# A change to a kernel

A Trainium2 kernel in raw Bass. Each change is traced through the code before it is run; then its result is given, and at the end why.

## The kernel

This version passes the check below. Parts that the changes do not touch are left out, as marked.

~~~python
from contextlib import ExitStack
import concourse.bass as bass
from concourse import mybir
F32 = mybir.dt.float32
F32R = mybir.dt.float32r
I32 = mybir.dt.int32
ACT = mybir.ActivationFunctionType
ALU = mybir.AluOpType
AXIS_X = mybir.AxisListType.X
P = 128
BANK = 512
HEADS = 16
EPS = 1e-5
RSQRT_SEED = 0x5F3759DF
HOISTED = 2
MISC_BANKS = (6, 7, 2)
SCORE_BANKS = (0, 1)
VALUE_BANKS = (3, 4, 5)
LAST_BANKS = (4, 5, 2, 6, 0, 1)
LAST_X1T_BANKS = (0, 3)
LAST_DOWN_BANKS = (3, 7)
# ... lines 22 to 28 stand in the diff
ACT_FIRST = "Ta C0 C1 E2 O0 X XH E3 C2 WO C3 Tb E0 O1 E1 Y1".split()
POOL_FIRST = "P2 Ta X P3 WO B Tb P0 P1 XS2".split()
ACT_FILLS = "Y1".split()
PE_FIRST = "T0 S2 T1 X1T S3 V0 XT G0 G1 T2 G2 G3 S0 T3 G4 G5 V1 S1 D0 O0 O1 D1".split()
DVE_FIRST = "M2 LN Z2 X1 M3 O0 H0 Z3 H1 H2 H3 M0 H4 O1 Z0 H5 M1 Y0 R0 Z1 R1 AG".split()
PE_END = "O0.7 O1.7 G5.7 p0 p1 xa xb wu g0 q0 q1 g1 g2 g3 g4 g5 d0 d1 m0 m1 e0 e1".split()
PE_IN_PIECES = "D0.7 D1.7".split()
ACT_END = ("E3.7 t0.7 t1.7 t2.7 h0.7 C2.7 t3.7 h1.7 C3.7 h2.7 t4.7 h3.7 O1.7 h4.7 xa t5.7 xb h5.7 "
           "t0.8 t1.8 h0.8 t2.8 h1.8 t3.8 h2.8 t4.8 h3.8 t5.8 h4.8 h5.8").split()
DVE_END = ("Z3.7 H0.7 H1.7 H2.7 H3.7 H4.7 O1.7 R0.7 na0 na1 na2 na3 na4 na5 na6 na7 na8 R1.7 nb0 na9 nb1 na10 nb2 na11 nb3 "
           "nb4 nb5 nb6 nb7 nb8 nb9 nb10 nb11 lb xa H5.7 xb H0.8 Y0.7 H1.8 Y1.7 H2.8 H3.8 H4.8 H5.8 Y0.8 Y1.8").split()
POOL_END = "P3.7 h0.7 h1.7 B.7 h2.7 h3.7 h4.7 la h5.7 h0.8 h1.8 h2.8 h3.8 h4.8 h5.8".split()
PE_START = "v0 XT v1 v2 v3 S0 v4 FL S1 v5 v6 v7 v8 v9".split()
ACT_START = "Ta X XH v0 v1 v2 v3 Tb v4 E0 v5 TG E1 v6 v7 v8 v9".split()
DVE_START = "LN B0 B1 B2 BC M0 BR s4 M1 Z0 Z1 s5 s6 s7 BI".split()
POOL_START = "XS F0 F1 F2 VZ Ta X Tb RZ P0 P1".split()
ACT_TS = "0 1 3 5 7 8 10 12 14".split()
T_BANKS_FIRST = (0, 2, 6)
T_BANKS = (4, 2, 6, 0)
STATS_AFTER = "k2 w0 w1 k3 k4 w2 t2 t3".split()
V_BANKS = (4, 5, None, 3, 7, 4, 5, 4, 3, None)
# ... lines 50 to 53 left out
KEYS_WHOLE = 64
QUANT = 1.0 / 127.0
def xattn_ffn_kernel(nc, x, ctx_in, ln_gamma, ln_beta, w_q, w_kv, w_out, b_out, gate,
                     w_gate, w_up, w_down, out):
    B, S, D = x.shape
    K = ctx_in.shape[1]
    INNER = w_q.shape[1]
    DH = INNER // HEADS
    HID = w_gate.shape[0]
    DC = D // P
    NT = S // P
    IC = INNER // P
    FC = HID // P
    HK = HEADS * K
    HG = HEADS // 2
    HB = HG // 2
    CR = B * K
    RC = (CR + P - 1) // P
    HALF = B // 2
    HC = HALF * K
    SCALE = DH ** -0.5
    NU = 2 * NT
    GK = HG * K
    BK = HB * K
    Q = NT * P
    WP = 4
    WK_AT = (0, 1, 2, 4, 6, IC)
    VS = 4
    LN_STEPS = 2 + 9
    X_STEPS = 4 + 12
    HALVES = 2
# ... lines 85 to 95 stand in the diff
    ctx_rows = ctx_in.rearrange("b k d -> (b k) d")
    v_scratch = nc.dram_tensor("v_scratch", (CR, INNER), F32, kind="Internal").ap()
    whole, weights_in, parts_in, before_loop = ExitStack(), ExitStack(), ExitStack(), ExitStack()
    with whole:
        def sem(name):
            return whole.enter_context(nc.semaphore(name))
        def sb(name, shape, dt=F32, where=whole):
            return where.enter_context(nc.sbuf_tensor(name, shape, dt))
        wo_hi = sb("wo_hi", [P, IC, D], F32R)
        wo_lo = sb("wo_lo", [P, IC, D], F32R)
        wv_hi = wo_hi[:].rearrange("p i d -> p (i d)").rearrange("p (c n) -> p c n", c=DC)
        wv_lo = wo_lo[:].rearrange("p i d -> p (i d)").rearrange("p (c n) -> p c n", c=DC)
        ident = sb("ident", [P, P])
# ... lines 109 to 111 left out
        bias = sb("bias", [P, D])
# ... lines 113 to 119 left out
        x_ln = sb("x_ln", [P, NT, D])
        x_hat = sb("x_hat", [P, NT, D])
        with weights_in:
            wv_raw = sb("wv_raw", [P, DC, INNER], where=weights_in)
            with ExitStack() as until_t:
                wqt_hi = sb("wqt_hi", [P, IC, D], F32R, where=until_t)
            wo_raw = sb("wo_raw", [P, IC, D], where=weights_in)
            stats1 = sb("stats1", [P, 2, 6], where=weights_in)
            mv1 = sb("mv1", [P, B * NT, 2], where=weights_in)
            var1 = sb("var1", [P, B * NT], where=weights_in)
            half1 = sb("half1", [P, B * NT], where=weights_in)
            tmp1 = sb("tmp1", [P, B * NT], where=weights_in)
        wg = sb("wg", [P, DC, HID], F32R)
        wu = sb("wu", [P, DC, HID], F32R)
        wd = sb("wd", [P, FC, D], F32R)
        with parts_in:
            ctx_raw = sb("ctx_raw", [P, RC, D], where=parts_in)
            wk_raw = sb("wk_raw", [P, DC, INNER], where=parts_in)
            wk_hi = sb("wk_hi", [P, DC, INNER], F32R, where=parts_in)
            wk_lo = sb("wk_lo", [P, DC, INNER], F32R, where=parts_in)
            wq_raw = sb("wq_raw", [P, DC, INNER], where=parts_in)
        t_all = sb("t_all", [P, DC, B, HK])
        with before_loop:
            wqt_lo = sb("wqt_lo", [P, IC, D], F32R, where=before_loop)
            kt_hi = sb("kt_hi", [P, IC, CR], F32R, where=before_loop)
            kt_lo = sb("kt_lo", [P, IC, CR], F32R, where=before_loop)
            sb("gap", [P, 160 + 2 * IC * D], where=before_loop)
            wg_raw = sb("wg_raw", [P, FC, D], where=before_loop)
            wu_raw = sb("wu_raw", [P, FC, D], where=before_loop)
            wd_raw = sb("wd_raw", [P, DC, HID], where=before_loop)
            ct_hi = sb("ct_hi", [P, DC, CR], F32R, where=before_loop)
            ct_lo = sb("ct_lo", [P, DC, CR], F32R, where=before_loop)
        t_hi = sb("t_hi", [P, DC, HK], F32R)
        t_lo = sb("t_lo", [P, DC, HK], F32R)
        xn = sb("xn", [P, DC, Q])
        xn_hi = sb("xn_hi", [P, DC, Q], F32R)
        xn_lo = sb("xn_lo", [P, DC, Q], F32R)
        probs = sb("probs", [P, NU, GK])
# ... lines 158 to 170 stand in the diff
            wu_t = sb("wu_t", [P, DC, HID], where=raw_read)
            wd_t = sb("wd_t", [P, FC, D], where=raw_read)
        h_hi = sb("h_hi", [P, FC, Q], F32R)
        h_lo = sb("h_lo", [P, FC, Q], F32R)
        x1_hat = sb("x1_hat", [P, NT, D])
        x2_hi = sb("x2_hi", [P, DC, Q], F32R)
        x2_lo = sb("x2_lo", [P, DC, Q], F32R)
        with ExitStack() as v_made:
            sb("slot", [P, NT, D], where=v_made)
            wg_t = sb("wg_t", [P, DC, HID], where=v_made)
        stream = sb("stream", [P, 2, NT, D])
        tanh_g = sb("tanh_g", [P, 2, Q])
        hid = sb("hid", [P, 2, Q])
        stats = sb("stats", [P, NT, 6])
        mv = sb("mv", [P, NT, 2])
        var_eps = sb("var_eps", [P, NT])
        rstd = sb("rstd", [P, NT])
        tmp = sb("tmp", [P, NT])
        spare = sb("spare", [P, 1])
        ps = whole.enter_context(nc.psum_tensor("ps", [P, 8, BANK], F32))
        ps_p = ps[:, 4:6, :]
        s_in = {n: sem(f"in_{n}") for n in "wq wv wo wg wu wd small".split()}
        s_ctx = [sem("in_ctx_first"), sem("in_ctx_rest")]
        s_wk = [sem(f"in_wk_{i}") for i in range(WP)]
        s_xs = [sem(f"x_for_stats_{i}") for i in range(4)]
        s_vrow = [sem(f"v_rows_{r}_stored") for r in range(RC)]
        s_ident0, s_ident = sem("ident_zeroed"), sem("ident_ready")
        s_job = sem("job_done")
# ... lines 199 to 210 left out
        xln_in, xres_in, v_in, y_out = sem("xln_in"), sem("xres_in"), sem("v_in"), sem("y_out")
        scores_done, pv_done = sem("scores_done"), sem("pv_done")
        pt_done, pt_rest_done = sem("pt_done"), sem("pt_rest_done")
# ... lines 214 to 227 left out
        probs_done, rest_done = sem("probs_whole_done"), sem("probs_rest_done")
        tlo_done, hlo_done = sem("tlo_done"), sem("hlo_done")
        xres_biased, xnlo_done = sem("xres_biased"), sem("xnlo_done")
        shared = [n for n in PE_ORDER if n in ("X1T", "XT", "V0", "V1", "G0", "G1", "G2", "G3", "G4", "G5", "D0", "D1", "O0", "O1")]
        bank = {n: MISC_BANKS[i % len(MISC_BANKS)] for i, n in enumerate(shared)}
        def last_user(b, name):
            at = shared.index(name) - len(MISC_BANKS)
            while at >= 0:
                n, k = shared[at], int(shared[at][1]) if shared[at][1].isdigit() else 0
# ... lines 237 to 257 left out
        def wait(eng, s, value):
            if isinstance(value, int) and value <= 0:
                return
            eng.wait_ge(s, value)
# ... lines 262 to 268 left out
        last_v = len(jobs) - 1
# ... lines 270 to 274 left out
        def banks_of(n):
# ... lines 276 to 278 left out
            if j[0] == "k":
                at = 2 * ((j[1] + 1) % 3) if j[1] > 0 else 6
                return [at, at + 1]
            if j[0] == "wq":
                return [6 + j[1] % 2]
            if j[0] == "t":
                m = n - first_t
                at = T_BANKS_FIRST[m] if m < len(T_BANKS_FIRST) else T_BANKS[m % len(T_BANKS)]
                return [at, at + 1]
            if j[0] == "v":
                at = V_BANKS[n - first_v]
                return [other if at is None else at]
# ... lines 291 to 294 left out
        act_t = {first_t + i for i in range(4 * IC) if str(i % 16) in ACT_TS}
# ... lines 296 to 303 left out
        holder, before = {}, []
# ... lines 305 to 316 left out
        def score_bank(b, u, r):
            return SCORE_BANKS[(2 * NU * b + 2 * u + r) % len(SCORE_BANKS)]
        def last(b):
            return isinstance(b, int) and b == B
        def hid_of(b, f):
            return t_all[:, 0, f, 0:Q] if last(b) else hid[:, f % 2, :]
        def tanh_of(b, f):
            return t_all[:, 1, f, 0:Q] if last(b) else tanh_g[:, f % 2, :]
        def gate_up_psum(b, f):
            if last(b):
                return ps[:, LAST_BANKS[f], :]
            return ps[:, FORMER_GATE_BANK if b == B - 1 and f == FC - 1 else bank[f"G{f}"], :]
        def value_bank(g, j):
            return bank[f"V{g}"] if j == 0 else VALUE_BANKS[j - 1]
# ... lines 331 to 336 stand in the diff
            return slice(t * P, (t + 1) * P)
        def down_psum(b, t):
            if last(b):
                return ps[:, LAST_DOWN_BANKS[t], 0:D]
            return ps[:, FORMER_DOWN_BANK if b == B - 1 and t == 0 else bank[f"D{t}"], 0:D]
        def x1t_psum(t):
            return ps[:, LAST_X1T_BANKS[t], 0:DC * P].rearrange("p (c q) -> p c q", c=DC)
        def rows(r):
            return min(P, CR - r * P)
        def psum_of(n):
            j, b = jobs[n], banks_of(n)[0]
            if j[0] == "ctx":
                return ps[:, b, 0:DC * P].rearrange("p (c r) -> p c r", c=DC)[:, :, 0:rows(j[1])]
            if j[0] == "v":
                return ps[0:rows(j[1]), b, :]
            if j[0] == "k":
                return ps[:, b:b + 2, 0:HC]
            if j[0] == "t":
                return ps[:, b:b + 2, 0:HC].rearrange("p e (b k) -> p e b k", k=K)
            return ps[:, b, :].rearrange("p (c r) -> p c r", c=2)
        def v_slot(r):
            return r if r < VS else VS - 2
        def target(n):
# ... lines 360 to 368 left out
            return t_all[:, j[3], j[2] * HALF:(j[2] + 1) * HALF,
                         2 * j[1] * K:2 * (j[1] + 1) * K].rearrange("p b (e k) -> p e b k", e=2)
        def parts(n):
            j = jobs[n]
            if j[0] == "ctx":
                cols = slice(j[1] * P, j[1] * P + rows(j[1]))
# ... lines 375 to 378 left out
            pairs = slice(2 * j[1], 2 * j[1] + 2)
            return [(psum_of(n), wqt_hi[:, pairs, :], wqt_lo[:, pairs, :])]
        def rsqrt(step, r, v, half, tmp):
            tt = nc.gpsimd.tensor_tensor
            n = v.shape[1]
            step(tt(half, v, consts[:, 1, 0:n], ALU.mult))
            step(nc.gpsimd.tensor_scalar(r.bitcast(I32), v.bitcast(I32), -0.5, RSQRT_SEED, ALU.mult, ALU.add))
            for _ in range(3):
                step(tt(tmp, r, r, ALU.mult))
# ... lines 388 to 407 left out
        def body(order, stages, b, now=True, ffn=True, nxt=True, later=()):
            for name in order:
# ... lines 410 to 416 left out
                if part == "ffn" and ffn:
                    fn(b, *args)
                if part == "ffn" and not ffn and "fill" in stages:
                    stages["fill"](name)
                if part == "next" and nxt:
# ... lines 422 to 428 left out
        block = whole.enter_context(nc.Block())
        @block.sync
        def _(sp):
            def weights_in_place(i):
                if i == 1:
                    sp.wait_ge(s_wol, 1)
                if i == 2:
                    sp.wait_ge(s_ln, 2 * X_STEPS)
                for f in range(FC // 2):
                    evacuated(sp, first_f + i * FC // 2 + f)
                sp.dma_start((wg, wu, wd)[i][:].bitcast(F32), (wg_t, wu_t, wd_t)[i][:]).then_inc(s_wf[i], 16)
            def load_res(b):
                if isinstance(b, int) and b == 0:
                    sp.wait_ge(s_job, last_v + 1)
                if isinstance(b, int) and b == 1:
                    sp.wait_ge(s_wf[0], 16)
                if not (isinstance(b, int) and b < 2):
                    sp.wait_ge(y_out, 16 * (b - 1))
                sp.dma_start(residual_of(b), x_dram[:, b]).then_inc(xres_in, 16)
            def load_ln(n):
                if n < B:
                    sp.wait_ge(xhat_done, NT * n)
                    sp.dma_start(x_ln[:], x_dram[:, n]).then_inc(xln_in, 16)
            def store(b):
                if last(b):
                    for t in range(NT):
                        sp.wait_ge(y_done, NT * (b - 1) + t + 1)
                        sp.dma_start(out_dram[:, b - 1, t], residual_of(b, 1)[:, t]).then_inc(y_out, 16)
                    return
                sp.wait_ge(y_done, NT * b)
                sp.dma_start(out_dram[:, b - 1], residual_of(b, 1)).then_inc(y_out, 16)
            def load_v_whole(n):
                if isinstance(n, int) and n == 1:
                    weights_in_place(0)
                    weights_in_place(1)
                    for s in s_vrow:
                        sp.wait_ge(s, 16)
                if isinstance(n, int) and n == 0:
# ... lines 467 to 488 stand in the diff
            for i in range(WP):
                cols = slice(i * INNER // WP, (i + 1) * INNER // WP)
                sp.dma_start(wk_raw[:, :, cols], w_kv_rows[:, :, cols]).then_inc(s_wk[i], 16)
                if i == 0:
                    sp.dma_start(ctx_raw[:, CTX_FIRST:RC - 1, :], whole_rows[:, CTX_FIRST:RC - 1, :]).then_inc(s_ctx[1], 16)
                    sp.dma_start(ctx_raw[0:rows(RC - 1), RC - 1, :], ctx_rows[(RC - 1) * P:CR, :]).then_inc(s_ctx[1], 16)
            sp.dma_start(wq_raw[:], w_q.rearrange("(c p) n -> p c n", p=P)).then_inc(s_in["wq"], 16)
            def load_room(b):
                sp.dma_start(x_room(b), x_dram[:, b]).then_inc(s_xs[(b - 1) % 4], 16)
            sp.dma_start(x_ln[:], x_dram[:, 0]).then_inc(xln_in, 16)
            for b in range(1, FIRST_X):
                load_room(b)
            sp.dma_start(wv_raw[:], w_kv_rows[:, :, INNER:2 * INNER]).then_inc(s_in["wv"], 16)
            for name, raw, w in (("wg", wg_raw, w_gate), ("wu", wu_raw, w_up), ("wd", wd_raw, w_down)):
                sp.dma_start(raw[:].bitcast(I32), w.rearrange("(r p) n -> p r n", p=P)).then_inc(s_in[name], 16)
            load_room(4)
            sp.dma_start(gamma[:], ln_gamma.rearrange("(c p) -> p c", p=P),
                          allow_slow_non_contiguous=True).then_inc(s_in["small"], 16)
            sp.dma_start(beta[:], ln_beta.rearrange("(c p) -> p c", p=P),
                          allow_slow_non_contiguous=True).then_inc(s_in["small"], 16)
            sp.dma_start(tgate[:], gate.rearrange("(a n) -> a n", a=1).to_broadcast([P, 1])).then_inc(s_in["small"], 16)
            sp.dma_start(bias[:], b_out.rearrange("(a n) -> a n", a=1).to_broadcast([P, D])).then_inc(s_in["small"], 16)
            for b in range(5, B):
# ... lines 512 to 523 stand in the diff
                for n in range(2):
                    evacuated(sp, first_v + 2 * r + n)
                sp.dma_start(v_scratch[r * P:r * P + rows(r), :],
                             v_out[0:rows(r), v_slot(r), :]).then_inc(s_vrow[r], 16)
                if r == 0:
                    load_wo(1)
# ... lines 530 to 541 stand in the diff
            other_rounds(SP_ORDER, stages)
            body(SP_ORDER, stages, B, now=False, nxt=False)
            sp.wait_ge(y_out, 16 * (B - 1 + NT))
        @block.tensor
        def _(pe):
            mm = nc.tensor.matmul
            def first_keys(o, ws):
                pe.wait_ge(s_wkh, 1)
                for n2 in range(2):
                    cols = slice(n2 * HC, (n2 + 1) * HC)
                    rows_read = (HC - 1) // P if n2 == 0 else RC - 1
                    pe.wait_ge(s_act, by_act[rows_read])
                    for c in range(DC):
                        mm(o[:, n2, :], wk_hi[:, c, ws], ct_hi[:, c, cols], start=c == 0, stop=False)
                    if n2 == 0:
                        pe.wait_ge(s_wkl, 1)
                    for c in range(DC):
                        mm(o[:, n2, :], wk_lo[:, c, ws], ct_hi[:, c, cols], start=False, stop=False)
            def last_of_first_keys(o, ws):
                for n2 in range(2):
                    cols = slice(n2 * HC, (n2 + 1) * HC)
                    pe.wait_ge(s_dve, by_dve[(HC - 1) // P if n2 == 0 else RC - 1])
                    for c in range(DC):
                        ins = mm(o[:, n2, :], wk_hi[:, c, ws], ct_lo[:, c, cols], start=False, stop=c == DC - 1)
                return ins
            def job(n):
# ... lines 568 to 575 left out
                if kind == "ctx":
# ... lines 577 to 579 left out
                    for c in range(DC):
                        ins = nc.tensor.transpose(o[:, c, :], ctx_raw[0:m, j[1], c * P:(c + 1) * P], ident[0:m, 0:m])
                if kind == "k":
                    i = j[1]
                    ws = slice(i * P, (i + 1) * P)
# ... lines 585 to 588 left out
                    for n2 in range(2) if i > 0 else ():
                        cols = slice(n2 * HC, (n2 + 1) * HC)
                        for c in range(DC):
                            mm(o[:, n2, :], wk_hi[:, c, ws], ct_hi[:, c, cols], start=c == 0, stop=False)
# ... lines 593 to 596 left out
                if kind == "wq":
                    if j[1] == 0:
                        pe.wait_ge(s_in["wq"], 16)
# ... lines 600 to 604 left out
                if kind == "t":
                    i, half, c = j[1:]
# ... lines 607 to 626 left out
                if kind in ("wg", "wu", "wd"):
                    if j[1] == 0:
                        which = ("wg", "wu", "wd").index(kind)
                        pe.wait_ge(s_float[which], 1)
                        if which > 0:
                            pe.wait_ge(s_large[which - 1], 1)
# ... lines 633 to 642 left out
                ins.then_inc(s_job, 1)
            def warm_up(at, times):
                for _ in range(times):
                    mm(ps[:, at, 0:P], tanh_g[:, 0, 0:P], tanh_g[:, 0, 0:P], start=True, stop=True)
            def keep_warm():
                for _ in range(2):
                    mm(ps[:, LAST_BANKS[0], 0:P], ident[:], ident[:], start=True, stop=True)
            def transpose_largest():
                pe.wait_ge(s_row, 1)
                pe.wait_ge(xn_done, DC)
                nc.tensor.transpose(ps[0:1, bank["XT"], 0:P], largest_row[:], ident[:]).then_inc(s_rows, 1)
# ... lines 654 to 664 left out
            def scores(b, u):
                g, t = divmod(u, NT)
# ... lines 667 to 670 left out
                qs = slice(t * P, (t + 1) * P)
                for r in range(2):
                    o = ps[:, score_bank(b, u, r), 0:BK]
                    wait(pe, sub_done, 2 * NU * b + 2 * u + r + 1 - len(SCORE_BANKS))
                    cols = slice((g * HG + r * HB) * K, (g * HG + (r + 1) * HB) * K)
                    for c in range(DC):
                        mm(o, xn_hi[:, c, qs], t_hi[:, c, cols], start=c == 0, stop=False)
                    if t == 0 and r == 0:
                        pe.wait_ge(tlo_done, 2 * b + g + 1)
                    for c in range(DC):
                        mm(o, xn_hi[:, c, qs], t_lo[:, c, cols], start=False, stop=False)
                    if u == 0 and r == 0:
                        pe.wait_ge(xnlo_done, b + 1)
                    for c in range(DC):
                        ins = mm(o, xn_lo[:, c, qs], t_hi[:, c, cols], start=False, stop=c == DC - 1)
                    ins.then_inc(scores_done, 1)
            def transpose_probs(b, g, t):
                u = NT * g + t
                pe.wait_ge(probs_done, NU * b + u + 1)
                if isinstance(b, int) and b == 0 and u == 0:
                    for at in (4, 5):
                        evacuated(pe, last_v - V_BANKS[::-1].index(at))
                if t == 0:
                    wait(pe, olo_done, NU * b + 2 * g)
# ... lines 695 to 701 stand in the diff
            def values(b, g):
                pe.wait_ge(pt_copied, NU * b + NT * (g + 1))
                pe.wait_ge(pt_rest_copied, 2 * b + g + 1)
                if g == 0:
                    pe.wait_ge(v_in, 16 * V_LOADS * (b + 1))
# ... lines 707 to 725 stand in the diff
                if isinstance(n, int) and n == 0:
                    evacuated(pe, last_t)
                    evacuated(pe, last_t - 1)
                if isinstance(n, int) and n == 1:
                    pe.wait_ge(s_flag, 1)
                claim(n - 1, "XT")
                for c in range(DC):
                    for t in range(NT):
                        ins = nc.tensor.transpose(ps[:, bank["XT"], c * Q + t * P:c * Q + (t + 1) * P],
                                                  x_hat[:, t, c * P:(c + 1) * P], ident[:])
                ins.then_inc(xt_done, 1)
            def transpose_x1(b):
                pe.wait_ge(x1hat_done, NT * b)
                for c in range(DC):
                    for t in range(NT):
                        ins = nc.tensor.transpose(ps[:, bank["X1T"], c * Q + t * P:c * Q + (t + 1) * P],
                                                  x1_hat[:, t, c * P:(c + 1) * P], ident[:])
                ins.then_inc(x2t_done, 1)
            def transpose_x1_tile(t):
# ... lines 745 to 749 left out
                for c in range(DC):
                    ins = nc.tensor.transpose(x1t_psum(t)[:, c, :], x1_hat[:, t, c * P:(c + 1) * P], ident[:])
                ins.then_inc(x2t_done, 1)
            def whole(ap, general):
                return ap.bitcast(F32) if general else ap
            def gate_up(b, f, general):
# ... lines 756 to 760 left out
                fs = slice(f * P, (f + 1) * P)
                o = gate_up_psum(b, f)
                for w, at in ((wg, 0), (wu, Q)):
                    for x2 in (x2_hi, x2_lo):
                        if f == 0 and at == 0 and x2 is x2_lo:
                            pe.wait_ge(x2lo_done, b)
                        for c in range(DC):
                            ins = mm(o[:, at:at + Q], whole(w[:, c, fs], general), whole(x2[:, c, :], general),
                                     start=x2 is x2_hi and c == 0, stop=x2 is x2_lo and c == DC - 1)
                ins.then_inc(gu_done, 1)
            def gate_up_last(f, general):
# ... lines 772 to 775 left out
                if LAST_BANKS[f] == bank["O1"]:
# ... lines 777 to 819 left out
            def project(b, t):
# ... lines 821 to 825 left out
                for i in range(IC):
                    if t == 0 and i % HR < 2:
                        pe.wait_ge(ohi_done, NU * b + 2 * (i // HR) + i % HR + 1)
                    mm(o, o_hi[:, i, ts], wo_hi[:, i, :], start=i == 0, stop=False)
                    mm(o, o_hi[:, i, ts], wo_lo[:, i, :], start=False, stop=False)
                    if t == 0 and i % HR < 2:
                        pe.wait_ge(olo_done, NU * b + 2 * (i // HR) + i % HR + 1)
# ... lines 833 to 870 left out
        def _(act):
            def copy(n):
                act.wait_ge(s_job, n + 1)
# ... lines 874 to 881 left out
            def wk_part(i):
                cols = slice(WK_AT[i] * P, WK_AT[i + 1] * P)
                act.wait_ge(s_wk[WK_AT[i] * WP // IC], 16)
                nc.scalar.copy(wk_hi[:, :, cols], wk_raw[:, :, cols]).then_inc(s_wkh, 1)
            def wout_hi():
                act.wait_ge(s_in["wo"], 16 * 4)
                act.wait_ge(s_job, last_v + 1)
                nc.scalar.copy(wo_hi[:], wo_raw[:]).then_inc(s_woh, 1)
# ... lines 890 to 898 left out
            def tanh_of_gate():
                act.wait_ge(s_in["small"], 64)
                nc.scalar.activation(tgate[:], tgate[:], ACT.Tanh).then_inc(s_tgate, 1)
            def exponentials(b, u):
                act.wait_ge(sub_done, 2 * (NU * b + u + 1))
                nc.scalar.activation(probs[:, u, :], probs[:, u, :], ACT.Exp, scale=SCALE).then_inc(exp_done, 1)
            def copy_pt(b, g, t):
                u = NT * g + t
                act.wait_ge(pt_done, NU * b + u + 1)
                if t == 0:
                    wait(act, pv_done, 2 * b + g)
# ... lines 910 to 913 left out
                nc.scalar.copy(pt[:, 0:HR, t * P:(t + 1) * P],
                               ps_p[:, 0, :].rearrange("k (j q) -> k j q", j=HR)).then_inc(pt_copied, 1)
                if t == NT - 1:
                    act.wait_ge(pt_rest_done, NU * b + u + 1)
                    nc.scalar.copy(pt[:, HR, :], ps_p[:, 1, 0:Q]).then_inc(pt_rest_copied, 1)
            def copy_o(b, g):
                act.wait_ge(pv_done, 2 * b + g + 1)
                for i in range(2):
                    n = 2 * g + i
                    if n == 0:
                        wait(act, proj_done, NT * b)
# ... lines 925 to 929 left out
            def split_t(n, g):
                if isinstance(n, int) and n == 0:
                    act.wait_ge(s_job, last_t + 1)
                    act.wait_ge(s_dve, max(by_dve[m] for m in by_dve if m <= last_t))
                    act.wait_ge(s_act, max(by_act[m] for m in by_act if m <= last_t))
                if not (isinstance(n, int) and n == 0):
                    act.wait_ge(scores_done, 2 * (NU * (n - 1) + NT * (g + 1)))
# ... lines 937 to 939 left out
            def affine_x(n):
                act.wait_ge(xt_done, n + 1)
                if isinstance(n, int) and n == 0:
                    act.wait_ge(s_in["small"], 64)
# ... lines 944 to 946 left out
                for c in range(DC):
                    nc.scalar.activation(xn[:, c, :], ps[:, bank["XT"], c * Q:(c + 1) * Q], ACT.Identity,
                                         scale=gamma[:, c:c + 1], bias=beta[:, c:c + 1]).then_inc(xn_done, 1)
            def split_x(n):
                act.wait_ge(xn_done, DC * (n + 1))
                if not (isinstance(n, int) and n == 0):
                    act.wait_ge(scores_done, 2 * NU * n)
                nc.scalar.copy(xn_hi[:], xn[:]).then_inc(xnhi_done, 1)
            def split_x2(b):
                act.wait_ge(x2t_done, b)
                nc.scalar.copy(x2_hi[:], ps[:, bank["X1T"], :].rearrange("p (c q) -> p c q", c=DC)).then_inc(x2hi_done, 1)
# ... lines 958 to 960 left out
            def tanh(b, f):
# ... lines 962 to 964 left out
                nc.scalar.activation(tanh_of(b, f), gate_up_psum(b, f)[:, 0:Q], ACT.Tanh,
                                     scale=QUANT / 2).then_inc(tanh_done, 1)
# ... lines 967 to 992 left out
        def _(pool):
            nc.gpsimd.memset(ident[:], 0.0).then_inc(s_ident0, 1)
            pool.wait_ge(s_ident0, 1)
            nc.gpsimd.affine_select(out=ident[:], in_=ident[:], compare_op=ALU.not_equal, fill=1.0,
# ... lines 997 to 999 left out
            for i in range(len(WK_AT) - 1):
                cols = slice(WK_AT[i] * P, WK_AT[i + 1] * P)
# ... lines 1002 to 1004 left out
            pool.wait_ge(s_in["wv"], 16)
# ... lines 1006 to 1014 left out
            def x_scales(first, end):
                pool.wait_ge(consts_set, 3)
                pool.wait_ge(s_aggr, NT * end)
                at = slice(NT * first, NT * end)
                step(nc.gpsimd.tensor_copy(mean1[:, at], mv1[:, at, 0]))
                step(nc.gpsimd.tensor_scalar(var1[:, at], mv1[:, at, 1], 1.0 + EPS, EPS * EPS, ALU.mult, ALU.add))
                rsqrt(step, rstd1[:, at], var1[:, at], half1[:, at], tmp1[:, at])
                assert steps[0] % X_STEPS == 0
            def to_float(i):
                name, raw = (("wg", wg_raw), ("wu", wu_raw), ("wd", wd_raw))[i]
                pool.wait_ge(s_in[name], 16)
                nc.gpsimd.tensor_copy(raw[:], raw[:].bitcast(I32)).then_inc(s_float[i], 1)
            def wout_lo():
                pool.wait_ge(s_woh, 1)
                nc.gpsimd.tensor_tensor(wo_lo[:], wo_raw[:], wo_hi[:].bitcast(F32), ALU.subtract).then_inc(s_wol, 1)
            def zero_rest():
                pool.wait_ge(s_job, last_t + 1)
                nc.gpsimd.memset(v_rest[:], 0.0).then_inc(v_zeroed, 1)
            def zero_ends():
                for row in range(RC):
                    if v_slot(row) < 2:
                        pool.wait_ge(s_vrow[row], 16)
                nc.gpsimd.memset(rest[:], 0.0).then_inc(rest_zeroed, 1)
# ... lines 1038 to 1056 stand in the diff
                nc.gpsimd.tensor_tensor(t_lo[:, :, cols], t_all[:, :, n, cols], t_hi[:, :, cols].bitcast(F32),
                                        ALU.subtract).then_inc(tlo_done, 1)
            def split_xn(n):
                pool.wait_ge(xnhi_done, n + 1)
                nc.gpsimd.tensor_tensor(xn_lo[:], xn[:], xn_hi[:].bitcast(F32), ALU.subtract).then_inc(xnlo_done, 1)
            def split_h(b, f):
                if b == 1 and f == 0:
                    pool.wait_ge(s_wf[2], 16)
                pool.wait_ge(hhi_done, FC * (b - 1) + f + 1)
                nc.gpsimd.tensor_tensor(h_lo[:, f, :], hid_of(b, f), h_hi[:, f, :].bitcast(F32),
                                        ALU.subtract).then_inc(hlo_done, 1)
            def normalise_x1_first_tile():
                pool.wait_ge(x2t_done, B - 1)
                pool.wait_ge(ln_step, LN_STEPS * B)
                nc.gpsimd.tensor_scalar(x1_hat[:, 0, :], residual_of(B, 1)[:, 0, :], mv[:, 0, 0:1], rstd[:, 0:1],
                                        ALU.subtract, ALU.mult).then_inc(last_x1hat, 1)
            def bias_x(b):
# ... lines 1074 to 1076 left out
                nc.gpsimd.tensor_tensor(residual_of(b), residual_of(b), bias[:].unsqueeze(1).to_broadcast([P, NT, D]),
# ... lines 1078 to 1080 left out
            for u in range(NU):
# ... lines 1082 to 1085 left out
            stages["XS"], stages["XS2"] = ("start", x_scales, 0, FIRST_X), ("first", x_scales, FIRST_X, B)
            stages["WO"] = ("first", wout_lo)
# ... lines 1088 to 1095 left out
        def _(dve):
            nc.vector.memset(tanh_g[:, 0, 0:P], 0.0).then_inc(s_warm, 1)
            def copy(n):
                dve.wait_ge(s_job, n + 1)
# ... lines 1100 to 1120 left out
            def gated_bias():
                dve.wait_ge(s_tgate, 1)
                nc.vector.tensor_scalar(bias[:], bias[:], tgate[:, 0:1], None, ALU.mult).then_inc(s_bias, 1)
# ... lines 1124 to 1132 left out
            def exactness():
                dve.wait_ge(s_rows, 1)
                nc.vector.reduce_max(largest_of_all[:], ps[0:1, bank["XT"], 0:P], AXIS_X).then_inc(s_flag, 1)
# ... lines 1136 to 1143 left out
            def maxima(b, u):
                half = 2 * (NU * b + u)
                psum = [ps[:, score_bank(b, u, r), 0:BK].rearrange("p (h k) -> p h k", k=K) for r in range(2)]
                heads = [slice(r * HB, (r + 1) * HB) for r in range(2)]
                for r in range(2):
                    dve.wait_ge(scores_done, half + r + 1)
                    if b > 0:
                        dve.wait_ge(sub_done, half + r + 1 - 2 * NU)
                    nc.vector.reduce_max(top[:, u, heads[r]], psum[r], AXIS_X).then_inc(max_done, 1)
                if b > 0:
                    dve.wait_ge(rest_done, NU * (b - 1) + u + 1)
                for r in range(2):
                    dve.wait_ge(max_done, half + r + 1)
# ... lines 1157 to 1160 left out
            def sums(b, u):
                dve.wait_ge(exp_done, NU * b + u + 1)
                if not (isinstance(b, int) and b == 0):
                    dve.wait_ge(probs_done, NU * (b - 1) + u + 1)
                nc.vector.reduce_sum(total[:, u, :], probs[:, u, :].rearrange("p (h k) -> p h k", k=K),
                                     AXIS_X).then_inc(sum_done, 1)
                dve.wait_ge(sum_done, NU * b + u + 1)
                nc.vector.reciprocal(total[:, u, :], total[:, u, :]).then_inc(rec_done, 1)
            def split_o(b, g):
                for i in range(2):
                    n = 2 * g + i
                    dve.wait_ge(ohi_done, NU * b + n + 1)
                    if n == 0:
                        wait(dve, proj_done, NT * b)
# ... lines 1175 to 1180 left out
            def hidden(b, f):
# ... lines 1182 to 1185 left out
                nc.vector.scalar_tensor_tensor(hid_of(b, f), tanh_of(b, f), 1.0,
                                               gate_up_psum(b, f)[:, 0:Q], ALU.add, ALU.mult).then_inc(gated, 1)
                dve.wait_ge(gated, n + 1)
                nc.vector.tensor_tensor(hid_of(b, f), hid_of(b, f), gate_up_psum(b, f)[:, Q:2 * Q],
                                        ALU.mult).then_inc(hid_done, 1)
            def normalise_x(n):
# ... lines 1192 to 1196 left out
                for t in range(NT):
                    col = NT * n + t
                    at = slice(col, col + 1) if isinstance(n, int) else bass.ds(col, 1)
                    nc.vector.tensor_scalar(x_hat[:, t, :], x_ln[:, t, :], mean1[:, at], rstd1[:, at],
                                            ALU.subtract, ALU.mult).then_inc(xhat_done, 1)
            def result(b, t):
                dve.wait_ge(down_done, NT * (b - 1) + t + 1)
                x1 = residual_of(b, 1)[:, t, :]
                nc.vector.scalar_tensor_tensor(x1, down_psum(b, t), 0.5 * QUANT ** 3, x1, ALU.mult, ALU.add).then_inc(y_done, 1)
            def residual(b, t):
# ... lines 1207 to 1210 left out
                nc.vector.scalar_tensor_tensor(x1, ps[:, bank[f"O{t}"], 0:D], tgate[:, 0:1], x1,
                                               ALU.mult, ALU.add).then_inc(x1_done, 1)
# ... lines 1213 to 1238 left out
            def normalise_x1(b):
                dve.wait_ge(ln_step, LN_STEPS * (b + 1))
                if b == 0:
                    dve.wait_ge(s_job, len(jobs))
                for t in range(NT):
                    nc.vector.tensor_scalar(x1_hat[:, t, :], residual_of(b)[:, t, :], mv[:, t, 0:1], rstd[:, t:t + 1],
                                            ALU.subtract, ALU.mult).then_inc(x1hat_done, 1)
            def scale_step_tile(t, i):
# ... lines 1247 to 1257 left out
                if i == 2:
                    nc.vector.tensor_scalar(rstd[:, col].bitcast(I32), var_eps[:, col].bitcast(I32), -0.5, RSQRT_SEED,
                                            ALU.mult, ALU.add).then_inc(counted, 1)
                elif i % 3 == 0:
                    nc.vector.tensor_tensor(tmp[:, col], rstd[:, col], rstd[:, col], ALU.mult).then_inc(counted, 1)
                elif i % 3 == 1:
                    nc.vector.scalar_tensor_tensor(tmp[:, col], tmp[:, col], -0.5, var_eps[:, col], ALU.mult,
                                                   ALU.mult).then_inc(counted, 1)
                else:
                    nc.vector.scalar_tensor_tensor(rstd[:, col], tmp[:, col], 1.5, rstd[:, col], ALU.add,
                                                   ALU.mult).then_inc(counted, 1)
            def normalise_last_tile():
                dve.wait_ge(last_ln_step, LN_STEPS)
                nc.vector.tensor_scalar(x1_hat[:, 1, :], residual_of(B, 1)[:, 1, :], mv[:, 1, 0:1], rstd[:, 1:2],
                                        ALU.subtract, ALU.mult).then_inc(x1hat_done, 1)
# ... lines 1273 to 1322 left out
~~~

## The check

Each version is built for the chip and then run in the instruction-level simulator with its race detector on. The run must end, and the outputs must be finite and agree with the reference within bounds. A version can fail by a data race, a semaphore race, a deadlock, NaN or inf, wrong values, a read of memory that it has not written, or a refusal by the build. The simulator fills memory that was never written with NaN and refuses most reads of bytes that still belong to an earlier tile. The race detector takes semaphore waits and drains, with what follows from them, as order. Queue order serves between TensorE's matmuls and transposes, except in the row-tile case below; on another engine it does not order a compute instruction's write after an earlier compute instruction's read, whatever the distance. It also counts as data races, when nothing orders them, two engines on one PSUM bank and 32-partition quadrant, reads included; two matmuls from different row tiles of one tiling mode into one bank and quadrant; and two Pool instructions in which different Q7 cores both read or both write the same 16 partitions, the cores being counted from each operand's start partition. A wait on an engine's compute instruction covers its earlier compute instructions. Most reads of SBUF or PSUM bytes last written under another tensor's name are refused, padding included.

## Change 1, to the kernel above

~~~diff
--- before.py
+++ after.py
@@ -22,7 +22,7 @@
 FORMER_GATE_BANK = 6
 FORMER_DOWN_BANK = 1
 PE_ORDER = "T0 S2 T1 X1T S3 V0 XT G0 G1 G2 T2 G3 S0 T3 G4 G5 V1 S1 O0 O1 D0 D1".split()
-DVE_ORDER = "LN1 M2 Z2 LN X1 M3 O0 H0 Z3 H1 H2 M0 H3 H4 O1 Z0 H5 M1 R0 Z1 R1 AG Y0 Y1".split()
+DVE_ORDER = "LN1 M2 LN Z2 X1 M3 O0 H0 Z3 H1 H2 H3 M0 H4 O1 Z0 H5 M1 R0 Z1 R1 AG Y0 Y1".split()
 ACT_ORDER = "Ta C0 C1 E2 X1 O0 X t0 XH WO t1 E3 t2 h0 C2 Tb t3 h1 C3 h2 t4 E0 h3 O1 h4 t5 h5 E1".split()
 POOL_ORDER = "P2 Ta X h0 P3 B WO h1 h2 h3 h4 Tb P0 h5 P1 XS2".split()
 SP_ORDER = "RES V LN WD OUT".split()
@@ -85,11 +85,11 @@
     HR = HG // HALVES
     NEW = K - KEYS_WHOLE
     ROOMS = 2
-    NEXT = HALVES * K
     assert KEYS_WHOLE + NEW == K
-    V_LOADS = HALVES + HG
-    REST = P // HR
-    assert HALVES * KEYS_WHOLE == P and 0 < HALVES * NEW <= REST and 1 + len(VALUE_BANKS) == HR
+    V_LOADS = HG + HG
+    PARTS = 2
+    ROWS = KEYS_WHOLE // PARTS
+    assert HR * ROWS == P and 0 < HALVES * NEW <= ROWS and 1 + len(VALUE_BANKS) == HR and HALVES * DH == P
     assert HB * K <= BANK and DC == 2 and NT == 2 and 2 * DH == P and RC == VS + 1 and K <= P
     x_dram = x.rearrange("b (t p) d -> p b t d", p=P)
     out_dram = out.rearrange("b (t p) d -> p b t d", p=P)
@@ -158,13 +158,13 @@
         top = sb("top", [P, NU, HG])
         total = sb("total", [P, NU, HG])
         v_whole = sb("v_whole", [P, 2, HR * DH])
-        v_rest = sb("v_rest", [P, 2, HR * DH])
+        v_rest = sb("v_rest", [P, 2, HALVES * DH])
         with ExitStack() as after_t:
             v_out = sb("v_out", [P, VS, INNER], where=after_t)
             x_rooms = sb("x_rooms", [P, 4 * NT, D], where=after_t)
         pt = sb("pt", [P, HR + 1, Q])
         rest = sb("rest", [P, ROOMS, P])
-        sb("pt_gap", [P, (HG - HR - 1) * Q - ROOMS * P])
+        packed = sb("packed", [P, ROOMS, HR * P])
         o_hi = sb("o_hi", [P, IC, Q], F32R)
         o_lo = sb("o_lo", [P, IC, Q], F32R)
         with ExitStack() as raw_read:
@@ -331,6 +331,8 @@
         def value_psum(g, i):
             at = bank[f"V{g}"] if i == 0 else VALUE_BANKS[0]
             return ps[:, at:at + (1 if i == 0 else HR - 1), 0:Q]
+        def quarter(c):
+            return slice(c * ROWS, (c + 1) * ROWS)
         def value_chunks(g, i):
             return slice(HR * g, HR * g + 1) if i == 0 else slice(HR * g + 1, HR * (g + 1))
         def tile(t):
@@ -467,22 +469,20 @@
                     sp.wait_ge(v_zeroed, 1)
                 wait(sp, pv_done, 2 * n)
                 v_rows = v_scratch.rearrange("(b k) n -> b k n", k=K)[n]
-                whole_keys = (slice(NEW, K), slice(0, KEYS_WHOLE))
-                for r in range(HALVES):
-                    half = slice(r * KEYS_WHOLE, (r + 1) * KEYS_WHOLE)
-                    sp.dma_start(v_whole[half].rearrange("k g (j d) -> k (g j) d", d=DH),
-                                 v_rows[whole_keys[r]].rearrange("k (h r d) -> k r h d", r=HALVES, d=DH)[:, r]).then_inc(v_in, 16)
-            def load_v_rest(n, r, heads=range(HR)):
+                by_bank = v_rows[0:KEYS_WHOLE].rearrange("(a k) (f c d) -> a c k f d", a=PARTS, c=HR, d=DH)
+                for a in range(PARTS):
+                    for c in range(HR):
+                        sp.dma_start(v_whole[quarter(c), a].rearrange("k (f d) -> k f d", d=DH), by_bank[a, c]).then_inc(v_in, 16)
+            def load_v_rest(n, *heads):
                 v_rows = v_scratch.rearrange("(b k) n -> b k n", k=K)[n]
-                by_head = v_rows.rearrange("k (g j r d) -> k r j g d", g=2, r=HALVES, d=DH)
-                rest_keys = (slice(0, NEW), slice(KEYS_WHOLE, K))
-                for j in heads:
-                    first, e = j * REST + r * NEW, (r + j) % 2
-                    sp.dma_start(v_rest[first:first + NEW, :, e * DH:(e + 1) * DH], by_head[rest_keys[r], r, j]).then_inc(v_in, 16)
+                by_head = v_rows[KEYS_WHOLE:K].rearrange("k (g h d) -> h k g d", g=2, d=DH)
+                for h in heads:
+                    e, c = divmod(h, HR)
+                    first = c * ROWS + e * ROWS // HALVES
+                    sp.dma_start(v_rest[first:first + NEW, :, e * DH:(e + 1) * DH], by_head[h]).then_inc(v_in, 16)
             def load_v(n):
                 load_v_whole(n)
-                for r in range(HALVES):
-                    load_v_rest(n, r)
+                load_v_rest(n, *range(HG))
             w_kv_rows = w_kv.rearrange("(c p) n -> p c n", p=P)
             whole_rows = ctx_rows[0:(RC - 1) * P, :].rearrange("(r p) d -> p r d", p=P)
             sp.dma_start(ctx_raw[:, 0:CTX_FIRST, :], whole_rows[:, 0:CTX_FIRST, :]).then_inc(s_ctx[0], 16)
@@ -512,12 +512,11 @@
                 sp.wait_ge(s_stat, NT * (b - 3))
                 load_room(b)
             sp.wait_ge(s_job, last_t + 1)
-            out_rows = w_out.rearrange("(i j r d) m -> j r d i m", j=2, r=HALVES, d=DH)
-            wo_pairs = wo_raw.rearrange("p (i j) m -> p j i m", j=2)
+            out_rows = w_out.rearrange("(g e c d) m -> g e d c m", e=HALVES, c=HR, d=DH)
             def load_wo(*which):
-                for j in which:
-                    for e in range(2):
-                        sp.dma_start(wo_pairs[e * DH:(e + 1) * DH, j], out_rows[j, (e + j) % 2]).then_inc(s_in["wo"], 16)
+                for g in which:
+                    for e in range(HALVES):
+                        sp.dma_start(wo_raw[e * DH:(e + 1) * DH, g * HR:(g + 1) * HR, :], out_rows[g, e]).then_inc(s_in["wo"], 16)
             load_ln(1)
             load_wo(0)
             for r in range(RC):
@@ -530,12 +529,11 @@
                 if r == 1:
                     sp.wait_ge(s_vrow[0], 16)
                     load_v_whole(0)
-                    load_v_rest(0, 0, range(HR - 1))
+                    load_v_rest(0, 0, 1, 2)
                 if r == 2:
-                    load_v_rest(0, 0, range(HR - 1, HR))
-                    load_v_rest(0, 1, range(HR // 2))
+                    load_v_rest(0, 3, 4, 5)
                 if r == 3:
-                    load_v_rest(0, 1, range(HR // 2, HR))
+                    load_v_rest(0, 6, 7)
             stages = {"RES": ("now", load_res), "LN": ("next", lambda n: load_ln(n + 1)), "WD": ("first", weights_in_place, 2),
                       "OUT": ("ffn", store), "V": ("next", load_v)}
             first_round(SP_ORDER, stages)
@@ -695,7 +693,7 @@
                 else:
                     pe.wait_ge(pt_copied, NU * b + u)
                 for j in range(HR):
-                    ins = nc.tensor.transpose(ps_p[:, 0, j * P:(j + 1) * P], probs[:, u, j * NEXT + NEW:j * NEXT + NEW + P], ident[:])
+                    ins = nc.tensor.transpose(ps_p[:, 0, j * P:(j + 1) * P], packed[:, (NU * b + u) % ROOMS, j * P:(j + 1) * P], ident[:])
                 ins.then_inc(pt_done, 1)
                 pe.wait_ge(rest_done, NU * b + u + 1)
                 nc.tensor.transpose(ps_p[:, 1, t * P:(t + 1) * P], rest[:, (NU * b + u) % ROOMS, :], ident[:]).then_inc(pt_rest_done, 1)
@@ -707,19 +705,16 @@
                 if isinstance(b, int) and b == 0 and g == 0:
                     evacuated(pe, last_v)
                 claim(b, f"V{g}")
-                for turn in range(2):
-                    for r in range(HALVES):
-                        for j in range(HR):
-                            if (j // 2 + j + r) % 2 == turn:
-                                e = (r + j) % 2
-                                half = slice(r * KEYS_WHOLE, (r + 1) * KEYS_WHOLE)
-                                mm(ps[e * DH:(e + 1) * DH, value_bank(g, j), 0:Q],
-                                   v_whole[half, g, j * DH:(j + 1) * DH], pt[half, j, :], start=True, stop=False)
-                for e in range(2):
-                    for j in range(HR):
-                        part = slice(j * REST, j * REST + HALVES * NEW)
-                        ins = mm(ps[e * DH:(e + 1) * DH, value_bank(g, j), 0:Q],
-                                 v_rest[part, g, e * DH:(e + 1) * DH], pt[part, HR, :], start=False, stop=True)
+                for a in range(PARTS):
+                    for c in range(HR):
+                        for e in range(HALVES):
+                            mm(ps[e * DH:(e + 1) * DH, value_bank(g, c), 0:Q],
+                               v_whole[quarter(c), a, (HALVES * g + e) * DH:(HALVES * g + e + 1) * DH],
+                               pt[quarter(c), HALVES * a + e, :], start=a == 0, stop=False)
+                for c in range(HR):
+                    for e in range(HALVES):
+                        ins = mm(ps[e * DH:(e + 1) * DH, value_bank(g, c), 0:Q],
+                                 v_rest[quarter(c), g, e * DH:(e + 1) * DH], pt[quarter(c), HR, :], start=False, stop=True)
                 ins.then_inc(pv_done, 1)
             def transpose_x(n):
                 pe.wait_ge(xhat_done, NT * (n + 1))
@@ -1038,19 +1033,19 @@
             def normalise(b, u):
                 pool.wait_ge(rec_done, NU * b + u + 1)
                 n = NU * b + u
-                pairs = probs[:, u, :].rearrange("p (j c) -> p j c", c=NEXT)
-                whole = pairs[:, :, NEW:NEW + P].rearrange("p j (r k) -> p j r k", r=HALVES)
-                scale = total[:, u, :].rearrange("p (j r) -> p j r", r=HALVES).unsqueeze(3)
-                nc.gpsimd.tensor_tensor(whole, whole, scale.to_broadcast([P, HR, HALVES, KEYS_WHOLE]),
-                                        ALU.mult).then_inc(probs_done, 1)
+                heads = probs[:, u, :].rearrange("p (h k) -> p h k", k=K)
+                whole = heads[:, :, 0:KEYS_WHOLE].rearrange("p h (a k) -> p h a k", a=PARTS)
+                scale = total[:, u, :].unsqueeze(2).unsqueeze(3)
+                wait(pool, pt_done, n + 1 - ROOMS)
+                nc.gpsimd.tensor_tensor(packed[:, n % ROOMS, :].rearrange("p (a h k) -> p h a k", a=PARTS, h=HG), whole,
+                                        scale.to_broadcast([P, HG, PARTS, ROWS]), ALU.mult).then_inc(probs_done, 1)
                 if n == 0:
                     pool.wait_ge(rest_zeroed, 1)
                 wait(pool, pt_rest_done, n + 1 - ROOMS)
-                at = probs[:, u, :]
-                ends = bass.AP(at.tensor, at.offset, [at.ap[0], [NEXT, HR], [NEXT - NEW, HALVES], [1, NEW]])
-                to = rest[:, n % ROOMS, :].rearrange("p (j k) -> p j k", j=HR)[:, :, 0:HALVES * NEW]
-                nc.gpsimd.tensor_tensor(to.rearrange("p j (r k) -> p j r k", r=HALVES), ends,
-                                        scale.to_broadcast([P, HR, HALVES, NEW]), ALU.mult).then_inc(rest_done, 1)
+                ends = heads[:, :, KEYS_WHOLE:K].rearrange("p (e c) k -> p e c k", e=HALVES)
+                to = rest[:, n % ROOMS, :].rearrange("p (c e k) -> p e c k", c=HR, e=HALVES)[:, :, :, 0:NEW]
+                by_half = total[:, u, :].rearrange("p (e c) -> p e c", e=HALVES).unsqueeze(3)
+                nc.gpsimd.tensor_tensor(to, ends, by_half.to_broadcast([P, HALVES, HR, NEW]), ALU.mult).then_inc(rest_done, 1)
             def split_t(n, g):
                 pool.wait_ge(thi_done, 2 * n + g + 1)
                 cols = slice(g * GK, (g + 1) * GK)
~~~

### Trace

1. The diff, in order.
- `DVE_ORDER`: `Z2` after `LN`, `H3` before `M0`.
- Constants: `NEXT` and `REST` go. `V_LOADS` is 16, `PARTS` 2, `ROWS` 32.
- SBUF: `v_rest` narrows from 4 to 2 heads wide. `pt_gap` is replaced by a live tensor, `packed` [P, 2, 512].
- `quarter(c)`: a 32-partition slice.
- SP: new splits of `v_whole` and `v_rest` loads, new row order of `wo_raw`, new split of first `load_v_rest` calls.
- PE: `transpose_probs` reads `packed`; `values` uses 32-row tiles.
- Pool: `normalise` writes `packed` instead of `probs` in place, then `rest`.

2. Sizes. `2 * DH == P` gives DH 64, INNER 1024, IC 8; NT 2 and DC 2 give D 256, Q 256. HG 8, HR 4, NU 4. G0 to G5 give FC 6. B and K are not printed, but `RC == VS + 1` is 5. B 8 and K 77 are tried as numbers: CR 616, NEW 13. The asserts hold: 4 * 32 = 128, 2 * 13 <= 32, 2 * 64 = 128.

3. Do the load counts match? `load_v_whole` issues 2 * 4 = 8 DMAs, each adding 16 to `v_in`. `load_v_rest` with 8 heads issues 8. In total 16 = `V_LOADS`. The first batch issues heads (0, 1, 2), (3, 4, 5), (6, 7), also 8. PE waits for 256 * (b + 1). The count closes.

4. Does the value layout agree with the probabilities? `by_bank[a, c]` holds keys 32a to 32a+31 and heads f*4+c, in partitions 32c to 32c+31, with f along the free axis (4 heads of 64). `packed` is viewed "(a h k)": column a*256 + h*32 + k. Transposing slice j covers a = j // 2, heads 4*(j % 2) to +3, so partition quarter c of `pt[:, j]` is head 4*(j % 2) + c of the group. PE reads `pt[quarter(c), 2a + e]`: head 4e + c. Weights are at f = 2g + e, head 8g + 4e + c. These agree.

5. The rest: `rest` is "(c e k)" with k 16 wide and 13 written; head 4e + c sits at 32c + 16e. `load_v_rest` has `first = c*32 + e*16`, columns e*64. For h = 6, e = 1, c = 2, first = 80. The unwritten rows and the other head's rows in those columns come from `memset(v_rest[:], 0.0)` and `memset(rest[:], 0.0)`, so full 32-row reads meet zeros. This agrees.

6. PSUM in `values`: row tile c writes only bank `value_bank(g, c)`, with e choosing partitions 0-63 or 64-127. Different row tiles never share a bank, and the start=True of e = 0 clears only its own quadrants. The output is head 8g + 4e + c at chunk 4g + c, half e; `out_rows` "(g e c d)" loads the same order into `wo_raw`. This closes too. All operands start at 0, 32, 64 or 96.

7. Reuse of `packed` rooms: at n = 2 Pool waits for `pt_done` 1, covering the transposes of n = 0 out of room 0. At n = 3 it waits for 2. PE waits for `probs_done` n + 1. Steady-state reuse is ordered. Pool reads `probs` and PE no longer does; `sums` already waits for the former round's `probs_done`. The moved `Z2` and `H3` keep their own waits.

8. Space and aliasing. Tensors opened in closed ExitStacks give their bytes to what follows. Offsets per partition from the start of `before_loop`: `wqt_lo` 8192, `kt_hi` to 27904, `kt_lo` to 47616, gap of 17024 to 64640, then `wg_raw`. After it closes: `t_hi`, `t_lo` to 19712, the three `xn` to 25856, `probs` to 35712, `top`, `total` to 35968, `v_whole` to 38016, `v_rest` formerly to 40064, `v_out` 16384 bytes to 56448, `x_rooms` to 64640. That meets `wg_raw` exactly, which supports the assumed sizes and stack placement.

9. New placement: `v_rest` ends at 39040, so `v_out` is 39040 to 55424, in four 4096-byte slots: slot 0 from 39040, slot 1 from 43136, slot 2 from 47232 to 51328. `after_t` closes, so `pt` begins at 39040 and takes 5120 bytes to 44160; `rest` takes 1024 to 45184; `packed` takes 4096 to 49280. Room 0 is 45184 to 47232, inside slot 1. Room 1 is 47232 to 49280: the first half of slot 2. Formerly `pt`, `rest` and the gap made 8192 bytes, exactly slots 0 and 1. This relation depends only on DH, Q and INNER, not on B or K.

10. Who uses slot 2? `v_slot(r)` returns r below 4 and `VS - 2` = 2 for r = 4. Rows 2 and 4 of V both pass through it: jobs v4, v5 and then v8, v9, each pair followed by a DMA to `v_scratch` that increments `s_vrow[2]` or `s_vrow[4]`.

11. Is Pool's first write of room 1 ordered after these? That write is `normalise(0, 1)`, stage P1 of `POOL_START` "XS F0 F1 F2 VZ Ta X Tb RZ P0 P1". RZ is `zero_ends`: `if v_slot(row) < 2: pool.wait_ge(s_vrow[row], 16)`. This takes rows 0 and 1 only. `normalise` at n = 1 waits for `rec_done` 2; `wait(pool, pt_done, 0)` is skipped. Room 0 at n = 0 is covered by the wait for row 1; room 1 has no such cover.

12. Could `rec_done` 2 carry the order? It follows Z1, which follows E1. `ACT_START` is "... v4 E0 v5 TG E1 v6 v7 v8 v9": E1 precedes the v8 copy. `DVE_START` names no v stage before Z1. PE runs S1 before v5 to v9. So the chain to P1 needs neither v8's copy nor the DMA of row 2 or row 4. SP's waits for every `s_vrow` stand in `load_v_whole(1)`, after the first values, and do not hold Pool.

13. Consequence: Pool writes 2048 bytes of `packed` room 1 with nothing against the row 2 store reading `v_out` slot 2, the v8 copy writing columns 0 to 511, and the row 4 store reading them. If v8 lands after P1, PE's transpose may also read bytes last written as `v_out`. The v copy's hidden waits could order it after row 2's store, but they cannot place P1 after that store or row 4's.

14. Other shifts: `o_lo` now ends at 65664, 1024 bytes into `wg_raw`; `wu_t` reaches 1024 bytes into `wu_raw` and `wd_t` as far into `wd_raw`. For `wu_t` the overlap is written by the third job of the kind, after the first job's transposes read those bytes. Other readers of the raw weights are left out, so this stays undecided. The end of the later tensors stays below the end of `ct_lo` at 92928, so space is not short.

15. Weighing: the value layout, counts, banks and room reuse all agree. Placement of `packed` room 1 over V slot 2 is unordered on every schedule, since no wait connects P1 with the stores of rows 2 and 4. A stale-name read is a possible companion that depends on timing; the missing order is certain. The forecast is a data race between Pool's first `packed` room 1 write and the V row traffic.

Verdict before the run: it fails with a data race (chance of passing: 6 in 100).

### Result

The version read memory that it had not written, or went out of bounds.

~~~text
RuntimeError: Attempt to read data for sbuf tensor v_out (id: 58) accessed memory that's potentially conflicting with
  - packed (line 103, 
~~~

## Trying a fix

Steps 9 to 13 found it: the refused `v_out` read meets bytes last written as `packed`, room 1 over slot 2; the message is cut after "line 103". A repair must confine `packed` to slots 0 and 1. Moving `rest` also undoes step 14's shift; a wait alone would not.

~~~diff
--- before.py
+++ after.py
@@ -161,8 +161,8 @@
         v_rest = sb("v_rest", [P, 2, HALVES * DH])
         with ExitStack() as after_t:
+            sb("v_gap", [P, 2 * HALVES * DH], where=after_t)
             v_out = sb("v_out", [P, VS, INNER], where=after_t)
             x_rooms = sb("x_rooms", [P, 4 * NT, D], where=after_t)
         pt = sb("pt", [P, HR + 1, Q])
-        rest = sb("rest", [P, ROOMS, P])
         packed = sb("packed", [P, ROOMS, HR * P])
         o_hi = sb("o_hi", [P, IC, Q], F32R)
@@ -188,4 +188,5 @@
         tmp = sb("tmp", [P, NT])
         spare = sb("spare", [P, 1])
+        rest = sb("rest", [P, ROOMS, P])
         ps = whole.enter_context(nc.psum_tensor("ps", [P, 8, BANK], F32))
         ps_p = ps[:, 4:6, :]
@@ -1027,4 +1028,5 @@
                 nc.gpsimd.memset(v_rest[:], 0.0).then_inc(v_zeroed, 1)
             def zero_ends():
+                pool.wait_ge(s_job, last_v + 1)
                 for row in range(RC):
                     if v_slot(row) < 2:
~~~

`v_out` returns to 40064, `packed` fills slot 1 exactly, and `o_hi` returns to 48256, so the existing waits for rows 0 and 1 suffice. `rest` now lies over `ct_lo`, so its memset waits for the last V job; no printed V job needs P0. It should end below 92928. The left-out waits and a second hidden fault are the remaining risk, and it is moderate. Chance of passing: 77 in 100.

The patched version passed the check.

The run confirms that the new layout and the wait hold in the simulator (not run on a chip). It does not prove either alone, nor that V jobs read `ct_lo`, which rests on left-out lines. The patch cures the fault and keeps both rooms of `packed`. The try's "must" was too strict: waits of Pool for the stores of rows 2 and 4 before P1 would also order this fault, without undoing step 14's shift (not run). As RZ now stands behind the last V job, it gives up the overlap of P0 and P1 with those jobs.

## Why change 1 failed

The check refuses a store that reads bytes last written under another name. Before the change `rest`, the tensor over the slots that Pool writes, ended inside slot 1, whose stores RZ awaits; slot 2 lay under `o_hi`, which no printed Pool line writes. A chip would be exposed too: probabilities could reach `v_scratch` as V rows (not run). The Trainium skill's DMA page says a transfer is known complete only at its semaphore's full count.

The trace in hindsight. Steps 9 to 12 reached the true place, but step 15 ranked its symptom wrongly, and step 13 was incomplete. Step 13 allowed a stale-name read in one direction: "PE's transpose may also read bytes last written as `v_out`". The mirror case, a store of `v_out` after P1, was not tested against the name rule, although that store is printed.

Step 13 had the numbers for it. A v8 copy of 512 columns is 2048 bytes, exactly the part of slot 2 under the second room. So a store meets `packed` bytes if P1 falls between the v4 copy and row 2's store, or between the v8 copy and row 4's store. The cut message does not show which of the two stores was refused. Step 15 called the read a "possible companion" and forecast the race report instead.

Step 14's overlap of `o_lo` with `wg_raw`, 1024 bytes, is absent in the patched version. Moving `rest` behind `spare` takes 1024 bytes out of the run before `o_hi`, so `o_lo` again ends at 64640, where `wg_raw` begins. Whether that overlap was itself a fault was not shown by a run.

To carry over. When a live tensor comes to lie over a staging buffer, map each of its rooms to the slots beneath and find what orders its first write against every user of each slot. Where that order is missing, test reads in both directions against the name rule before forecasting a race.
